# A change to a kernel

A Trainium2 kernel in raw Bass. Each change is traced through the code before it is run; then its result is given, and at the end why.

## The inputs

From the reference program:

~~~python
kernel_name = 'mk_adaln_ffn_d1_seqx_r4_4d2ea3'
~~~

The reference program's inputs, by name, type and shape:

~~~text
x: float32 [8, 256, 512]
cond_2048: float32 [8, 512]
L0_cond_W_emb: float32 [512, 1024]
L0_cond_b_emb: float32 [1024]
L0_cond_g_norm: float32 [512]
L0_cond_W_qkv: float32 [512, 1536]
L0_cond_g_q: float32 [32]
L0_cond_g_k: float32 [32]
L0_cond_W_out: float32 [512, 512]
L0_ffn_w1: float32 [1408, 512]
L0_ffn_w2: float32 [512, 1408]
L0_ffn_w3: float32 [1408, 512]
~~~

## The kernel

This version passes the check below. Parts that the changes do not touch are left out, as marked.

~~~python
from contextlib import ExitStack
import concourse.bass as bass
from concourse import mybir
F32 = mybir.dt.float32
F32R = mybir.dt.float32r
BF16 = mybir.dt.bfloat16
I32 = mybir.dt.int32
ALU = mybir.AluOpType
ACT = mybir.ActivationFunctionType
AX = mybir.AxisListType
P = 128
HEADS = 16
RMS_EPS = 1e-6
QUANT_EPS = 1e-5
MAGIC = 1.5 * 2.0**23
RSQRT_BITS = float(0x5F3759DF)
NEWTON = 13
Y_CHAIN = 6
H_CHAIN = 5
BODY_TEXT = """
    load_x 0 / stack 0 / load_res 0 / load_res 1 / modulation 0
    gate_up 0 / gate_up 1 / gate_up 2 / gate_up 3 / turn_y 1 / square_x 0 / square_x 1 / rsqrt_x 0 / rsqrt_x 1
# ... lines 23 to 38 left out
STAGES = {"A1": "load_x modulation square_x rsqrt_x norm_x turn_x qkv square_qk reduce_qk rsqrt_qk norm_qk turn_qk",
# ... lines 40 to 42 left out
AHEAD = {"A1": 1, "S": 0, "A2": 0, "F": -1, "Y": -1, "P": 0}
STAGE_OF = {name: stage for stage, names in STAGES.items() for name in names.split()}
STAGE_OF["turn_y 1"] = "Y"
BODY = [(STAGE_OF.get(item.strip(), STAGE_OF[item.split()[0]]), item.split()[0], int(item.split()[1]))
        for line in BODY_TEXT.strip().splitlines() for item in line.split("/")]
TURNED_W = [3 * p + k for p in range(12) for k in range(3 if p not in (3, 7) else 2)]
BANKS = {"scores": [0, 1], "turn_max": [0, 1], "exp": [5, 6], "pv": [2, 7], "proj": [2, 7], "turn_y": [7, 2],
         "turn_x": [4, 3], "qkv": [4, 3], "turn_qk": [4, 3],
         "gate_up": [5, 6, 7, 2, 3], "turn_h": [7, 2, 5], "out": [6, 5]}
SETUP_BANKS = [5, 6]
SETUP_USES = ([("P", "turn_cond", 0), ("P", "turn_rows", 0), ("P", "mod", 0), ("P", "mod", 1), ("P", "turn_mod", 0)],
              [("P", "total", 0)], [("P", "turn_w", n) for n in TURNED_W])
def is_use(step):
    return step[1] in BANKS and not (step[1] in ("qkv", "proj") and step[2] % 3)
BANK = {}
for _name, _banks in BANKS.items():
    for _n, _use in enumerate(u for u in BODY if u[1] == _name and is_use(u)):
        BANK[_use] = _banks[_n % len(_banks)]
for _n, _use in enumerate(u for uses in SETUP_USES for u in uses):
    BANK[_use] = SETUP_BANKS[_n % len(SETUP_BANKS)]
QK_TURNS = [k for _, name, k in BODY if name == "turn_qk"]
PER = [sum(BANK[u] == b for u in BODY if is_use(u)) for b in range(8)]
def wait(engine, semaphore, value):
    if not isinstance(value, int) or value > 0:
        engine.wait_ge(semaphore, value)
def block_ffn(nc, x, cond, w_emb, b_emb, g_norm, w_qkv, g_q, g_k, w_out, w1, w2, w3, out):
    BATCH, TOKENS, D = x.shape
    HID = w1.shape[0]
    HD = D // HEADS
    KC = D // P
    HC = HID // P
    TT = TOKENS // P
    QUADS = P // HD
    SLOTS = 8
    CHUNKS = [(0, 512), (512, 512), (1024, HID - 1024)]
# ... lines 78 to 80 left out
    with ExitStack() as ctx:
        def sb(name, shape, dt=F32):
            return ctx.enter_context(nc.sbuf_tensor(name, shape, dt))
        def sem(name):
            return ctx.enter_context(nc.semaphore(name))
        bank = [ctx.enter_context(nc.psum_tensor(f"bank{b}", [P, 512], F32)) for b in range(8)]
        full = [sem(f"full{b}") for b in range(8)]
        empty = [sem(f"empty{b}") for b in range(8)]
        ident = sb("ident", [P, P])
# ... lines 90 to 92 left out
        wqkv_hi = sb("wqkv_hi", [P, KC, 3 * D], F32R)
        wqkv_lo = sb("wqkv_lo", [P, KC, 3 * D], F32R)
        wout_hi = sb("wout_hi", [P, KC, D], F32R)
        wout_lo = sb("wout_lo", [P, KC, D], F32R)
        w1t = sb("w1t", [P, KC, HID], BF16)
        w3t = sb("w3t", [P, KC, HID], BF16)
        w2t = sb("w2t", [P, HC, D], BF16)
        rows = sb("rows", [3 * KC, P])
        cols = sb("cols", [P, 3 * KC])
        cols1 = sb("cols1", [P, KC])
        cond_t = sb("cond_t", [P, KC, BATCH])
# ... lines 104 to 107 left out
        abs_part = sb("abs_part", [P, 12])
# ... lines 109 to 119 left out
        ss_qk = sb("ss_qk", [P, TT * 2 * HEADS])
        nt_qk = sb("nt_qk", [P, 4, TT * 2 * HEADS])
        v_sb = sb("v_sb", [P, TT, D])
        stacks = sb("stacks", [P, 2, HEADS, TOKENS], F32R)
        neg_max = sb("neg_max", [P, TT, HEADS])
        max_rows = sb("max_rows", [HEADS // 2, 2, TOKENS], F32R)
        with nc.sbuf_tensor("split", [P, 2 * KC, 2, TOKENS], F32R) as split:
            pass
        probs = sb("probs", [P, SLOTS, TT, TOKENS])
        o_f = sb("o_f", [P, 2, TOKENS])
        with nc.sbuf_tensor("h_second", [P, HID], F32) as h_second:
            pass
        o_parts = sb("o_parts", [P, 2, KC, TOKENS], F32R)
        y_max = sb("y_max", [P, TT])
        y_rec = sb("y_rec", [P, TT])
# ... lines 135 to 145 left out
        both = stacks[:, :, :, :].rearrange("p s h n -> p (s h) n")
        q_stack, k_stack = stacks[:, 0, :, :], stacks[:, 1, :, :]
# ... lines 148 to 150 left out
        tanh = ffn_buf[:, 3:5, :]
        x_res = ffn_buf[:, 5:7, :]
        landing = [ffn_buf[:, 3 * n:3 * n + 3, :].rearrange("p a n -> p (a n)") for n in range(2)]
        qk_flat = qk[:, :, :, :].rearrange("p t a d -> p (t a d)")
        x_in = qk_flat[:, 0:TT * D].rearrange("p (t d) -> p t d", t=TT)
        probs_flat = probs[:, :, :, :].rearrange("p h t n -> p (h t n)")
        emb = [(probs_flat[:, 0:KC * D].rearrange("p (c n) -> p c n", n=D), 0, 0, KC),
               (probs_flat[:, KC * D:(KC + 2) * D].rearrange("p (c n) -> p c n", n=D), 1, 0, 2),
               (qk_flat[:, TT * D:(TT + 2) * D].rearrange("p (c n) -> p c n", n=D), 1, 2, KC)]
        cond_sb = o_f[0:BATCH, :, :].rearrange("p a b -> p (a b)")
        mod_sb = v_sb[0:BATCH, :, :].rearrange("p a b -> p (a b)")
        ident_made, const_made = sem("ident_made"), sem("const_made")
        rows_loaded, emb_loaded, gqk_loaded = sem("rows_loaded"), sem("emb_loaded"), sem("gqk_loaded")
        cols_ready, gqk_ready, mod_ready = sem("cols_ready"), sem("gqk_ready"), sem("mod_ready")
        w_hi_ready, w_lo_ready, eye_added = sem("w_hi_ready"), sem("w_lo_ready"), sem("eye_added")
        abs_summed, mean_chain, w_ternary = sem("abs_summed"), sem("mean_chain"), sem("w_ternary")
        stage_loaded = [sem(f"stage_loaded{n}") for n in range(2)]
        x_loaded, x_squared, x_chain, x_normed = sem("x_loaded"), sem("x_squared"), sem("x_chain"), sem("x_normed")
        mod_picked, x_hi_ready, x_lo_ready = sem("mod_picked"), sem("x_hi_ready"), sem("x_lo_ready")
        qk_squared, qk_reduced = sem("qk_squared"), sem("qk_reduced")
        qk_chain, qk_normed, split_hi_ready = sem("qk_chain"), sem("qk_normed"), sem("split_hi_ready")
# ... lines 172 to 179 left out
        def filled(use, i):
            return full[BANK[use]], uses_before(use, i) + 1
        def emptied(use, i):
            return empty[BANK[use]], uses_before(use, i)
        def drained(use, i):
            return empty[BANK[use]], uses_before(use, i) + 1
        w1_v = w1.rearrange("(c p) d -> p c d", p=P)
        w3_v = w3.rearrange("(c p) d -> p c d", p=P)
        PIECES = 2 * KC + 24
        FIRST_ABS, FIRST_TERNARY = 2 * KC, 2 * KC + 12
        def ffn_piece(p):
            k, c = divmod(p, 4)
            if k < 2:
                lo, hi = 3 * c, min(3 * c + 3, HC)
                return (w1_v, w3_v)[k][:, lo:hi, :], (hi - lo) * D, k, range(lo, hi)
            return w2[c * P:(c + 1) * P, :], HID, 2, range(c, c + 1)
        def turned(p):
            return [u for u in SETUP_USES[2] if u[2] // 3 == p]
        def piece_number(name, k):
            return {"w_qkv": 0, "w_out": KC, "w_abs": FIRST_ABS, "ternary": FIRST_TERNARY}[name] + k
        def landed(n):
            return stage_loaded[n % 2], 16 * (n // 2 + 1)
        def split_part(k, low):
            half, is_k = divmod(k, 2)
            c = KC * is_k + 2 * half
            return split[:, c:c + 2, is_k if low else 1 - is_k, :]
        def merged(steps, extra):
            mixed, n = [], 0
            for k, s in enumerate(steps):
                mixed.append(s)
                while n < len(extra) and n * len(steps) <= k * len(extra):
                    mixed.append(extra[n])
                    n += 1
            return mixed + extra[n:]
        def active(i):
            return [s for s in BODY if 0 <= i + AHEAD[s[0]] < BATCH]
        a1_only = active(-1)
        at = a1_only.index(("A1", "turn_x", 0))
        PHASES_BEFORE = [
            (-1, [("P", "vectors", 0)] + a1_only[:at] + [("P", "w_qkv", c) for c in range(KC)]
             + merged(a1_only[at:], [("P", "w_out", c) for c in range(KC)]
                      + [("P", "w_abs", p) for p in range(12)] + [("P", "sums", 0)])),
            (0, merged(active(0), [("P", "ternary", p) for p in range(12)])),
            (1, BODY)]
        LOOP = range(2, BATCH - 1)
        PHASES_AFTER = [(BATCH - 1, active(BATCH - 1)), (BATCH, active(BATCH))]
# ... lines 226 to 237 left out
        def uses_before(use, b):
            if isinstance(b, int):
                return place.get((use, b), -1)
            return b * PER[BANK[use]] + (place[use, 2] - 2 * PER[BANK[use]])
        def run(engine, step):
            for i, steps in PHASES_BEFORE:
                for stage, name, k in steps:
                    step(name, k, 0 if stage == "P" else i + AHEAD[stage])
            with engine.Fori(LOOP.start, LOOP.stop) as i:
                for stage, name, k in BODY:
                    step(name, k, i + AHEAD[stage])
            for i, steps in PHASES_AFTER:
                for stage, name, k in steps:
                    step(name, k, i + AHEAD[stage])
        @block.sync
        def _(sp):
            def load_piece(n):
                if n >= 2:
                    m = n - 2
                    if m < FIRST_ABS:
                        sp.wait_ge(w_lo_ready, m + 1)
                    elif m < FIRST_TERNARY:
                        sp.wait_ge(abs_summed, m - FIRST_ABS + 1)
                    else:
                        for use in turned(m - FIRST_TERNARY):
                            sp.wait_ge(*filled(use, 0))
                if n < KC:
                    src, width = w_qkv[n * P:(n + 1) * P, :], 3 * D
                elif n < 2 * KC:
                    src, width = w_out[(n - KC) * P:(n - KC + 1) * P, :], D
                else:
                    src, width = ffn_piece((n - 2 * KC) % 12)[:2]
                dst = landing[n % 2][:, 0:width]
                if len(src.shape) == 3:
                    dst = dst.rearrange("p (c d) -> p c d", d=D)
                sp.dma_start(dst, src).then_inc(stage_loaded[n % 2], 16)
            def address_next():
                sp.wait_ge(rows_loaded, 48)
            def step(name, k, b):
                if name == "vectors":
                    sp.dma_start(cond_sb[:, :], cond).then_inc(rows_loaded, 16)
                    sp.dma_start(rows[0:2 * KC, :], b_emb.rearrange("(c p) -> c p", p=P)).then_inc(rows_loaded, 16)
                    sp.dma_start(rows[2 * KC:3 * KC, :], g_norm.rearrange("(c p) -> c p", p=P))\
                      .then_inc(rows_loaded, 16)
                elif name == "load_x":
                    wait(sp, *filled(("A1", "turn_qk", QK_TURNS[-1]), b - 1))
                    address_next()
                    sp.dma_start(x_in[:, :, :], x_v[b]).then_inc(x_loaded, 16)
                    if isinstance(b, int) and b == 0:
                        emb_v = w_emb.rearrange("(c p) n -> p c n", p=P)
                        for dst, n, lo, hi in emb:
                            sp.dma_start(dst, emb_v[:, lo:hi, n * D:(n + 1) * D]).then_inc(emb_loaded, 16)
                        load_piece(0)
                        load_piece(1)
                        for r in range(QUADS):
                            for col, src in ((gq_col, g_q), (gk_col, g_k)):
                                sp.dma_start(col[HD * r:HD * r + HD, :], src.rearrange("(d a) -> d a", a=1))\
                                  .then_inc(gqk_loaded, 16)
                elif name in ("w_qkv", "w_out", "w_abs", "ternary"):
                    if piece_number(name, k) + 2 < PIECES:
                        load_piece(piece_number(name, k) + 2)
                elif name == "load_res":
                    wait(sp, stored[k], 16 * b)
                    address_next()
                    sp.dma_start(x_res[:, k, :], x_v[b][:, k, :]).then_inc(res_loaded[k], 16)
                elif name == "place_max":
                    sp.wait_ge(*drained(("A2", "turn_max", k), b))
                    sp.dma_start(q_stack[3 * HD:3 * HD + 1, 8 * k:8 * k + 8, :].bitcast(F32),
                                 max_rows[:, k, :].bitcast(F32)).then_inc(max_placed[k], 16)
                elif name == "store":
                    sp.wait_ge(*drained(("F", "out", k), b))
                    address_next()
                    sp.dma_start(out_v[b][:, k, :], x_res[:, k, :]).then_inc(stored[k], 16)
                elif name == "stack":
                    sp.wait_ge(*drained(("A1", "turn_qk", QK_TURNS[-1]), b))
                    for r in range(QUADS):
                        rows_of = slice(HD * r, HD * r + HD)
                        for which, part in ((0, 1), (1, 0)):
                            sp.dma_start(stacks[0:HD, which, r::QUADS, :].bitcast(F32),
                                         split[rows_of, KC * which:KC * which + KC, part, :].bitcast(F32))\
                              .then_inc(stack_loaded, 16)
                        for row in (1, 2):
                            sp.dma_start(both[HD * row:HD * row + HD, r::QUADS, :].bitcast(F32),
                                         split[rows_of, :, row - 1, :].bitcast(F32)).then_inc(stack_loaded, 16)
            run(sp, step)
            for t in range(TT):
                sp.wait_ge(stored[t], 16 * BATCH)
        STACK_DMAS = 16 * 4 * QUADS
        @block.gpsimd
        def _(pool):
            def step(name, k, b):
                if name == "vectors":
                    pool.memset(ident[:, :], 0.0).then_inc(ident_made, 1)
                    pool.wait_ge(ident_made, 1)
                    pool.affine_select(out=ident[:, :], in_=ident[:, :], compare_op=ALU.not_equal, fill=1.0,
                                       base=0, pattern=[[-1, P]], channel_multiplier=1).then_inc(ident_made, 1)
                elif name == "turn_x":
                    pool.wait_ge(x_hi_ready, 2 * b + k + 1)
                    wait(pool, *filled(("A1", "qkv", 15), b - 1))
                    pool.tensor_tensor(x_lo[:, 2 * k:2 * k + 2, :].rearrange("p c n -> p (c n)"), scratch[:, k, :],
                                       x_hi[:, 2 * k:2 * k + 2, :].rearrange("p c n -> p (c n)").bitcast(F32),
                                       ALU.subtract).then_inc(x_lo_ready, 1)
                elif name == "square_qk":
                    t, part = divmod(k, 2)
                    pool.wait_ge(*drained(("A1", "qkv", 3 * k), b))
                    if k < 2:
                        pool.wait_ge(x_lo_ready, 2 * b + 2)
                    else:
                        pool.wait_ge(qk_reduced, 4 * b + k - 1)
                    pool.tensor_tensor(scratch[:, k % 2, :], qk[:, t, part, :], qk[:, t, part, :], ALU.mult)\
                        .then_inc(qk_squared, 1)
                elif name == "norm_qk":
                    t, part = divmod(k, 2)
                    pool.wait_ge(qk_chain, NEWTON * (b + 1))
                    v = qk[:, t, part, :].rearrange("p (h d) -> p h d", d=HD)
                    r = nt_qk[:, 3, HEADS * k:HEADS * k + HEADS].unsqueeze(2).to_broadcast([P, HEADS, HD])
                    pool.tensor_tensor(v, v, r, ALU.mult).then_inc(qk_normed, 1)
                elif name == "split_o":
                    pool.wait_ge(o_hi_ready, 4 * b + k + 1)
                    wait(pool, *filled(("A2", "proj", 3), b - 1))
                    pool.tensor_tensor(o_lo[:, k, :], o_f[:, k % 2, :], o_hi[:, k, :].bitcast(F32), ALU.subtract)\
                        .then_inc(o_lo_ready, 1)
            run(pool, step)
        @block.scalar
        def _(act):
            def step(name, k, b):
# ... lines 364 to 371 left out
                        act.copy(mod_sb[:, n * D:(n + 1) * D], bank[BANK[use]][0:BATCH, :])\
                           .then_inc(empty[BANK[use]], 1)
                elif name == "w_qkv":
                    act.wait_ge(*landed(k))
                    act.copy(wqkv_hi[:, k, :], landing[k % 2]).then_inc(w_hi_ready, 1)
                elif name == "w_out":
                    act.wait_ge(eye_added, k + 1)
                    act.copy(wout_hi[:, k, :], landing[k % 2][:, 0:D]).then_inc(w_hi_ready, 1)
                elif name == "w_abs":
                    n = piece_number(name, k)
                    act.wait_ge(*landed(n))
                    piece = landing[n % 2][:, 0:ffn_piece(k)[1]]
                    act.activation(piece, piece, ACT.Abs, accum_out=abs_part[:, k:k + 1]).then_inc(abs_summed, 1)
                elif name == "ternary":
                    _, _, m, blocks = ffn_piece(k)
                    for q, use in enumerate(turned(k)):
# ... lines 388 to 392 left out
                        else:
                            lo, hi = 4 * q, min(4 * q + 4, HC)
                            dst = w2t[:, lo:hi, k % 4 * P:(k % 4 + 1) * P]
                            src = src[:, 0:(hi - lo) * P].rearrange("p (c n) -> p c n", n=P)
                        act.activation(dst, src, ACT.Identity, bias=unmagic_col[:, 0:1]).then_inc(empty[BANK[use]], 1)
                elif name == "square_x":
                    act.wait_ge(x_loaded, 16 * (b + 1))
# ... lines 400 to 484 left out
                elif name == "turn_h":
                    use, (t, q) = ("F", "turn_h", k), divmod(k, 3)
                    lo, hi = 4 * q, min(4 * q + 4, HC)
                    act.wait_ge(*filled(use, b))
                    wait(act, *(filled(("F", "out", 0), b) if t else filled(("F", "out", 1), b - 1)))
                    act.activation(h_t[:, lo:hi, :].rearrange("p c n -> p (c n)"), bank[BANK[use]][:, 0:(hi - lo) * P],
                                   ACT.Identity, bias=unmagic_col[:, 0:1]).then_inc(empty[BANK[use]], 1)
            act.wait_ge(const_made, 4)
            run(act, step)
        @block.tensor
        def _(pe):
            def split_product(dst, part, parts, start_of):
                a, w = parts
                for c in range(KC):
                    ins = pe.matmul(dst, a(c), w(c), start=(part == 0 and c == 0), stop=(part == 2 and c == KC - 1))
                return ins
            def step(name, k, b):
                if name == "vectors":
# ... lines 503 to 509 left out
                    use = ("P", "turn_rows", 0)
                    pe.transpose(bank[BANK[use]][:, 0:3 * KC], rows[:, :], ident[0:3 * KC, 0:3 * KC])\
                      .then_inc(full[BANK[use]], 1)
                    pe.wait_ge(emb_loaded, 48)
                    pe.wait_ge(*drained(("P", "turn_cond", 0), 0))
                    for n in range(2):
                        use = ("P", "mod", n)
                        wait(pe, *emptied(use, 0))
                        for piece, m, lo, hi in emb:
                            for c in range(lo, hi if m == n else lo):
                                ins = pe.matmul(bank[BANK[use]][0:BATCH, :], cond_t[:, c, :], piece[:, c - lo, :],
                                                start=(c == 0), stop=(c == KC - 1))
                        ins.then_inc(full[BANK[use]], 1)
                    use = ("P", "turn_mod", 0)
                    pe.wait_ge(*drained(("P", "mod", 0), 0))
# ... lines 525 to 529 left out
                    ins.then_inc(full[BANK[use]], 1)
                elif name == "sums":
                    use = ("P", "total", 0)
                    pe.wait_ge(abs_summed, 12)
                    wait(pe, *emptied(use, 0))
                    pe.matmul(bank[BANK[use]][:, 0:12], ones[:, :], abs_part[:, :], start=True, stop=True)\
                      .then_inc(full[BANK[use]], 1)
                elif name == "ternary":
                    n = piece_number(name, k)
                    m = ffn_piece(k)[2]
                    pe.wait_ge(w_ternary, 2 * (k + 1))
                    for q, use in enumerate(turned(k)):
                        wait(pe, *emptied(use, 0))
                        blocks = range(4) if m < 2 else range(min(4, HC - 4 * q))
                        for c in blocks:
                            ins = pe.transpose(bank[BANK[use]][:, c * P:(c + 1) * P],
                                               landing[n % 2][:, (4 * q + c) * P:(4 * q + c + 1) * P], ident[:, :])
                        ins.then_inc(full[BANK[use]], 1)
                elif name == "turn_x":
                    use = ("A1", "turn_x", k)
# ... lines 550 to 557 left out
                elif name == "qkv":
# ... lines 559 to 561 left out
                    if part == 0:
                        wait(pe, *emptied(use, b))
                        if n == 0:
                            pe.wait_ge(x_hi_ready, 2 * (b + 1))
                            if isinstance(b, int) and b == 0:
                                pe.wait_ge(w_hi_ready, KC)
                    if n == 0 and part == 1 and isinstance(b, int) and b == 0:
                        pe.wait_ge(w_lo_ready, KC)
# ... lines 570 to 606 left out
                elif name == "exp":
                    use = ("A2", "exp", k)
                    if k % 8 == 0:
                        pe.wait_ge(max_placed[k // 8], 16 * (b + 1))
                    wait(pe, *emptied(use, b))
                    for t in range(TT):
                        ins = pe.matmul(bank[BANK[use]][:, t * TOKENS:(t + 1) * TOKENS],
                                        k_stack[0:3 * HD + 1, k, t * P:(t + 1) * P], q_stack[0:3 * HD + 1, k, :],
                                        start=True, stop=True)
                    ins.then_inc(full[BANK[use]], 1)
                elif name == "pv":
                    use = ("A2", "pv", k)
                    if k == 0:
                        pe.wait_ge(*drained(("A1", "qkv", 15), b))
                    pe.wait_ge(*drained(("A2", "exp", 4 * k + 2), b))
                    pe.wait_ge(*drained(("A2", "exp", 4 * k + 3), b))
# ... lines 623 to 654 left out
                elif name == "gate_up":
# ... lines 656 to 658 left out
                    if m == 0:
                        pe.wait_ge(*drained(("Y" if t else "A2", "turn_y", t), b))
                        if isinstance(b, int) and b == 0 and t == 0:
                            pe.wait_ge(*drained(turned(11)[-1], 0))
                    wait(pe, *emptied(use, b))
                    for c in range(KC):
# ... lines 665 to 679 left out
                    for c in range(HC):
                        ins = pe.matmul(bank[BANK[use]][:, :], h_t[:, c, :], w2t[:, c, :], start=(c == 0), stop=(c == HC - 1))
                    ins.then_inc(full[BANK[use]], 1)
            pe.wait_ge(const_made, 4)
            run(pe, step)
        @block.vector
        def _(dve):
# ... lines 687 to 706 left out
            def step(name, k, b):
                if name == "vectors":
# ... lines 709 to 711 left out
                    dve.wait_ge(*drained(use, 0))
                    dve.tensor_scalar(cols1[:, :], cols[:, 0:KC], 1.0, None, ALU.add).then_inc(cols_ready, 1)
                    dve.wait_ge(cols_ready, 1)
                    use = ("P", "turn_mod", 0)
# ... lines 716 to 723 left out
                elif name == "modulation":
                    if isinstance(b, int) and b == 0:
                        dve.wait_ge(*drained(("P", "turn_mod", 0), 0))
                        dve.wait_ge(gqk_loaded, 32 * QUADS)
                        dve.scalar_tensor_tensor(out=gqk[:, :], in0=gq_col[:, :], scalar=float(HD) ** -0.5,
                                                 in1=gk_col[:, :], op0=ALU.mult, op1=ALU.mult).then_inc(gqk_ready, 1)
                    wait(dve, *drained(("A1", "turn_x", 1), b - 1))
                    dve.tensor_copy(mod_cur[:, :], mod_all[:, b, :]).then_inc(mod_picked, 1)
                elif name == "w_qkv":
                    dve.wait_ge(w_hi_ready, k + 1)
                    dve.tensor_tensor(wqkv_lo[:, k, :], landing[k % 2], wqkv_hi[:, k, :].bitcast(F32), ALU.subtract)\
                       .then_inc(w_lo_ready, 1)
                elif name == "w_out":
                    dve.wait_ge(*landed(piece_number(name, k)))
                    diag = landing[k % 2][:, k * P:(k + 1) * P]
                    dve.tensor_tensor(diag, diag, ident[:, :], ALU.add).then_inc(eye_added, 1)
                    dve.wait_ge(w_hi_ready, KC + k + 1)
                    dve.tensor_tensor(wout_lo[:, k, :], landing[k % 2][:, 0:D], wout_hi[:, k, :].bitcast(F32), ALU.subtract)\
                       .then_inc(w_lo_ready, 1)
                elif name == "sums":
                    use = ("P", "total", 0)
                    dve.wait_ge(*filled(use, 0))
                    dve.tensor_reduce(w_sum[:, :], bank[BANK[use]][:, 0:12].rearrange("p (m c) -> p m c", c=4),
                                      AX.X, ALU.add).then_inc(empty[BANK[use]], 1)
                    dve.wait_ge(*drained(use, 0))
                    dve.tensor_scalar(w_mean[:, :], w_sum[:, :], 1.0 / (HID * D), QUANT_EPS, ALU.mult, ALU.max)\
                       .then_inc(mean_chain, 1)
                    dve.wait_ge(mean_chain, 1)
                    dve.reciprocal(w_scale[:, :], w_mean[:, :]).then_inc(mean_chain, 1)
                    dve.tensor_scalar(w_cst[:, 0:1], w_mean[:, 0:1], 0.5 / 127.0, None, ALU.mult)
                    dve.tensor_scalar(w_cst[:, 1:3], w_mean[:, 1:3], 1.0 / 127.0, None, ALU.mult).then_inc(mean_chain, 1)
                    dve.wait_ge(mean_chain, 3)
                elif name == "ternary":
                    n = piece_number(name, k)
                    _, width, m, _ = ffn_piece(k)
                    piece = landing[n % 2][:, 0:width]
                    dve.wait_ge(*landed(n))
                    dve.tensor_scalar(piece, piece, w_scale[:, m:m + 1], MAGIC, ALU.mult, ALU.add).then_inc(w_ternary, 1)
                    dve.wait_ge(w_ternary, 2 * k + 1)
                    dve.tensor_scalar(piece, piece, MAGIC + 1.0, MAGIC - 1.0, ALU.min, ALU.max).then_inc(w_ternary, 1)
                elif name == "rsqrt_x":
                    if k == 0:
# ... lines 766 to 773 left out
                elif name == "turn_x":
                    dve.wait_ge(*drained(("A1", "turn_x", k), b))
                    wait(dve, *filled(("A1", "qkv", 15), b - 1))
                    dve.tensor_copy(x_hi[:, 2 * k:2 * k + 2, :].rearrange("p c n -> p (c n)"), scratch[:, k, :])\
                       .then_inc(x_hi_ready, 1)
# ... lines 779 to 849 left out
                elif name == "round_h":
# ... lines 851 to 854 left out
                    dve.tensor_reduce(h_max[:, col], h_f[k], AX.X, ALU.max,
                                      apply_absolute_value=True).then_inc(h_chain, 1)
                    dve.wait_ge(h_chain, base + 1)
                    dve.tensor_scalar(h_max[:, col], h_max[:, col], y_gu[:, col], QUANT_EPS, ALU.mult, ALU.max)\
# ... lines 859 to 866 left out
                elif name == "out":
# ... lines 868 to 871 left out
                    dve.scalar_tensor_tensor(out=x_res[:, k, :], in0=bank[BANK[use]][:, :], scalar=h_out[:, k:k + 1],
                                             in1=x_res[:, k, :], op0=ALU.mult, op1=ALU.add)\
                       .then_inc(empty[BANK[use]], 1)
            dve.memset(magic_col[:, :], MAGIC).then_inc(const_made, 1)
            dve.memset(unmagic_col[:, :], -MAGIC).then_inc(const_made, 1)
            dve.memset(ones[:, :], 1.0).then_inc(const_made, 1)
            dve.memset(k_stack[3 * HD:3 * HD + 1, :, :].bitcast(F32), 1.0).then_inc(const_made, 1)
            run(dve, step)
_INS = ["x", "cond_2048", "L0_cond_W_emb", "L0_cond_b_emb", "L0_cond_g_norm", "L0_cond_W_qkv", "L0_cond_g_q",
        "L0_cond_g_k", "L0_cond_W_out", "L0_ffn_w1", "L0_ffn_w2", "L0_ffn_w3"]
def kernel(**inputs):
# ... lines 883 to 888 left out
    for name in _INS:
        a = _np.ascontiguousarray(inputs[name])
        arrays[f"in_{name}"] = a
        aps[name] = nc.dram_tensor(f"in_{name}", a.shape, _mybir.dt.from_np(a.dtype), kind="ExternalInput").ap()
    out = nc.dram_tensor("out_0", inputs["x"].shape, _mybir.dt.float32, kind="ExternalOutput").ap()
# ... lines 894 to 899 left out
~~~

## The check

Each version is built for the chip and then run in the instruction-level simulator with its race detector on. The run must end, and the outputs must be finite and agree with the reference within bounds. A version can fail by a data race, a semaphore race, a deadlock, NaN or inf, wrong values, a read of memory that it has not written, or a refusal by the build. The simulator fills memory that was never written with NaN and refuses most reads of bytes that still belong to an earlier tile.

## Change 1, to the kernel above

~~~diff
--- before.py
+++ after.py
@@ -94,8 +94,7 @@
         wqkv_lo = sb("wqkv_lo", [P, KC, 3 * D], F32R)
         wout_hi = sb("wout_hi", [P, KC, D], F32R)
         wout_lo = sb("wout_lo", [P, KC, D], F32R)
-        w1t = sb("w1t", [P, KC, HID], BF16)
-        w3t = sb("w3t", [P, KC, HID], BF16)
+        w13t = sb("w13t", [P, 2, KC, HID], BF16)
         w2t = sb("w2t", [P, HC, D], BF16)
         rows = sb("rows", [3 * KC, P])
         cols = sb("cols", [P, 3 * KC])
@@ -120,14 +119,20 @@
         ss_qk = sb("ss_qk", [P, TT * 2 * HEADS])
         nt_qk = sb("nt_qk", [P, 4, TT * 2 * HEADS])
         v_sb = sb("v_sb", [P, TT, D])
+        with nc.sbuf_tensor("raw_stacks", [P, 5, 3 * D], F32) as raw_stacks:
+            pass
         stacks = sb("stacks", [P, 2, HEADS, TOKENS], F32R)
         neg_max = sb("neg_max", [P, TT, HEADS])
         max_rows = sb("max_rows", [HEADS // 2, 2, TOKENS], F32R)
         with nc.sbuf_tensor("split", [P, 2 * KC, 2, TOKENS], F32R) as split:
             pass
+        with nc.sbuf_tensor("raw_probs", [P, 2, 3 * D], F32) as raw_probs:
+            pass
         probs = sb("probs", [P, SLOTS, TT, TOKENS])
         o_f = sb("o_f", [P, 2, TOKENS])
         with nc.sbuf_tensor("h_second", [P, HID], F32) as h_second:
+            pass
+        with nc.sbuf_tensor("raw_o", [P, 3 * D], F32) as raw_o:
             pass
         o_parts = sb("o_parts", [P, 2, KC, TOKENS], F32R)
         y_max = sb("y_max", [P, TT])
@@ -151,20 +156,30 @@
         tanh = ffn_buf[:, 3:5, :]
         x_res = ffn_buf[:, 5:7, :]
         landing = [ffn_buf[:, 3 * n:3 * n + 3, :].rearrange("p a n -> p (a n)") for n in range(2)]
+        w1t, w3t = w13t[:, 0, :, :], w13t[:, 1, :, :]
+        w13_flat = w13t[:, :, :, :].rearrange("p m c n -> p (m c n)").bitcast(F32)
+        w2_flat = w2t[:, :, :].rearrange("p c n -> p (c n)").bitcast(F32)
+        w_emb_sb = w13_flat[:, 0:KC * 2 * D].rearrange("p (c n) -> p c n", n=2 * D)
+        raw = ([w13_flat[:, KC * 2 * D:], w2_flat[:, 0:3 * D], raw_probs[:, 0, :], raw_probs[:, 1, :]]
+               + [raw_stacks[:, n, :] for n in range(5)] + [raw_o[:, :]] + landing)
+        QKV_PLACE = [10, 11, 9, 8]
+        wqkv_raw = [raw[p] for p in QKV_PLACE]
+        wout_raw = [landing[c % 2][:, c // 2 * D:(c // 2 + 1) * D] for c in range(KC)]
+        junk = w1t.rearrange("p c n -> p (c n)")
         qk_flat = qk[:, :, :, :].rearrange("p t a d -> p (t a d)")
         x_in = qk_flat[:, 0:TT * D].rearrange("p (t d) -> p t d", t=TT)
-        probs_flat = probs[:, :, :, :].rearrange("p h t n -> p (h t n)")
-        emb = [(probs_flat[:, 0:KC * D].rearrange("p (c n) -> p c n", n=D), 0, 0, KC),
-               (probs_flat[:, KC * D:(KC + 2) * D].rearrange("p (c n) -> p c n", n=D), 1, 0, 2),
-               (qk_flat[:, TT * D:(TT + 2) * D].rearrange("p (c n) -> p c n", n=D), 1, 2, KC)]
         cond_sb = o_f[0:BATCH, :, :].rearrange("p a b -> p (a b)")
         mod_sb = v_sb[0:BATCH, :, :].rearrange("p a b -> p (a b)")
         ident_made, const_made = sem("ident_made"), sem("const_made")
         rows_loaded, emb_loaded, gqk_loaded = sem("rows_loaded"), sem("emb_loaded"), sem("gqk_loaded")
         cols_ready, gqk_ready, mod_ready = sem("cols_ready"), sem("gqk_ready"), sem("mod_ready")
         w_hi_ready, w_lo_ready, eye_added = sem("w_hi_ready"), sem("w_lo_ready"), sem("eye_added")
-        abs_summed, mean_chain, w_ternary = sem("abs_summed"), sem("mean_chain"), sem("w_ternary")
-        stage_loaded = [sem(f"stage_loaded{n}") for n in range(2)]
+        abs_summed = [sem("abs_summed_act"), sem("abs_summed_dve")]
+        mean_chain, w_ternary = sem("mean_chain"), sem("w_ternary")
+        raw_loaded = [sem(f"raw_loaded{p}") for p in range(12)]
+        ones_row_made = sem("ones_row_made")
+        wqkv_loaded = [sem(f"wqkv_loaded{c}") for c in range(KC)]
+        wout_loaded = [sem(f"wout_loaded{c}") for c in range(KC)]
         x_loaded, x_squared, x_chain, x_normed = sem("x_loaded"), sem("x_squared"), sem("x_chain"), sem("x_normed")
         mod_picked, x_hi_ready, x_lo_ready = sem("mod_picked"), sem("x_hi_ready"), sem("x_lo_ready")
         qk_squared, qk_reduced = sem("qk_squared"), sem("qk_reduced")
@@ -185,8 +200,6 @@
             return empty[BANK[use]], uses_before(use, i) + 1
         w1_v = w1.rearrange("(c p) d -> p c d", p=P)
         w3_v = w3.rearrange("(c p) d -> p c d", p=P)
-        PIECES = 2 * KC + 24
-        FIRST_ABS, FIRST_TERNARY = 2 * KC, 2 * KC + 12
         def ffn_piece(p):
             k, c = divmod(p, 4)
             if k < 2:
@@ -195,10 +208,6 @@
             return w2[c * P:(c + 1) * P, :], HID, 2, range(c, c + 1)
         def turned(p):
             return [u for u in SETUP_USES[2] if u[2] // 3 == p]
-        def piece_number(name, k):
-            return {"w_qkv": 0, "w_out": KC, "w_abs": FIRST_ABS, "ternary": FIRST_TERNARY}[name] + k
-        def landed(n):
-            return stage_loaded[n % 2], 16 * (n // 2 + 1)
         def split_part(k, low):
             half, is_k = divmod(k, 2)
             c = KC * is_k + 2 * half
@@ -213,13 +222,14 @@
             return mixed + extra[n:]
         def active(i):
             return [s for s in BODY if 0 <= i + AHEAD[s[0]] < BATCH]
-        a1_only = active(-1)
-        at = a1_only.index(("A1", "turn_x", 0))
+        first = active(-1)
+        at, turns = first.index(("A1", "turn_x", 0)), first.index(("A1", "turn_qk", 0))
         PHASES_BEFORE = [
-            (-1, [("P", "vectors", 0)] + a1_only[:at] + [("P", "w_qkv", c) for c in range(KC)]
-             + merged(a1_only[at:], [("P", "w_out", c) for c in range(KC)]
-                      + [("P", "w_abs", p) for p in range(12)] + [("P", "sums", 0)])),
-            (0, merged(active(0), [("P", "ternary", p) for p in range(12)])),
+            (-1, [("P", "vectors", 0)] + first[:at] + [("P", "w_qkv", c) for c in range(KC)]
+             + merged(first[at:turns], [("P", "w_abs", p) for p in range(12)] + [("P", "sums", 0)])
+             + [("P", "ternary", p) for p in range(9)] + [("P", "ones_row", 0)] + first[turns:]
+             + [("P", "ternary", p) for p in range(9, 12)]),
+            (0, merged(active(0), [("P", "w_out", c) for c in range(KC)])),
             (1, BODY)]
         LOOP = range(2, BATCH - 1)
         PHASES_AFTER = [(BATCH - 1, active(BATCH - 1)), (BATCH, active(BATCH))]
@@ -251,26 +261,12 @@
                     step(name, k, i + AHEAD[stage])
         @block.sync
         def _(sp):
-            def load_piece(n):
-                if n >= 2:
-                    m = n - 2
-                    if m < FIRST_ABS:
-                        sp.wait_ge(w_lo_ready, m + 1)
-                    elif m < FIRST_TERNARY:
-                        sp.wait_ge(abs_summed, m - FIRST_ABS + 1)
-                    else:
-                        for use in turned(m - FIRST_TERNARY):
-                            sp.wait_ge(*filled(use, 0))
-                if n < KC:
-                    src, width = w_qkv[n * P:(n + 1) * P, :], 3 * D
-                elif n < 2 * KC:
-                    src, width = w_out[(n - KC) * P:(n - KC + 1) * P, :], D
-                else:
-                    src, width = ffn_piece((n - 2 * KC) % 12)[:2]
-                dst = landing[n % 2][:, 0:width]
+            def load_raw(p):
+                src, width = ffn_piece(p)[:2]
+                dst = raw[p][:, 0:width]
                 if len(src.shape) == 3:
                     dst = dst.rearrange("p (c d) -> p c d", d=D)
-                sp.dma_start(dst, src).then_inc(stage_loaded[n % 2], 16)
+                sp.dma_start(dst, src).then_inc(raw_loaded[p], 16)
             def address_next():
                 sp.wait_ge(rows_loaded, 48)
             def step(name, k, b):
@@ -284,18 +280,21 @@
                     address_next()
                     sp.dma_start(x_in[:, :, :], x_v[b]).then_inc(x_loaded, 16)
                     if isinstance(b, int) and b == 0:
-                        emb_v = w_emb.rearrange("(c p) n -> p c n", p=P)
-                        for dst, n, lo, hi in emb:
-                            sp.dma_start(dst, emb_v[:, lo:hi, n * D:(n + 1) * D]).then_inc(emb_loaded, 16)
-                        load_piece(0)
-                        load_piece(1)
+                        sp.dma_start(w_emb_sb, w_emb.rearrange("(c p) n -> p c n", p=P)).then_inc(emb_loaded, 16)
+                        for c in range(KC):
+                            sp.dma_start(wqkv_raw[c], w_qkv[c * P:(c + 1) * P, :]).then_inc(wqkv_loaded[c], 16)
                         for r in range(QUADS):
                             for col, src in ((gq_col, g_q), (gk_col, g_k)):
                                 sp.dma_start(col[HD * r:HD * r + HD, :], src.rearrange("(d a) -> d a", a=1))\
                                   .then_inc(gqk_loaded, 16)
-                elif name in ("w_qkv", "w_out", "w_abs", "ternary"):
-                    if piece_number(name, k) + 2 < PIECES:
-                        load_piece(piece_number(name, k) + 2)
+                        for p in range(8):
+                            load_raw(p)
+                elif name == "w_qkv":
+                    sp.wait_ge(w_lo_ready, k + 1)
+                    load_raw(QKV_PLACE[k])
+                elif name == "w_out":
+                    sp.wait_ge(*filled(turned(10 + k % 2)[-1], 0))
+                    sp.dma_start(wout_raw[k], w_out[k * P:(k + 1) * P, :]).then_inc(wout_loaded[k], 16)
                 elif name == "load_res":
                     wait(sp, stored[k], 16 * b)
                     address_next()
@@ -309,6 +308,9 @@
                     address_next()
                     sp.dma_start(out_v[b][:, k, :], x_res[:, k, :]).then_inc(stored[k], 16)
                 elif name == "stack":
+                    if isinstance(b, int) and b == 0:
+                        for p in range(4, 9):
+                            sp.wait_ge(*filled(turned(p)[-1], 0))
                     sp.wait_ge(*drained(("A1", "turn_qk", QK_TURNS[-1]), b))
                     for r in range(QUADS):
                         rows_of = slice(HD * r, HD * r + HD)
@@ -326,7 +328,11 @@
         @block.gpsimd
         def _(pool):
             def step(name, k, b):
-                if name == "vectors":
+                if name == "ones_row":
+                    for p in range(4, 9):
+                        pool.wait_ge(*filled(turned(p)[-1], 0))
+                    pool.memset(k_stack[3 * HD:3 * HD + 1, :, :].bitcast(F32), 1.0).then_inc(ones_row_made, 1)
+                elif name == "vectors":
                     pool.memset(ident[:, :], 0.0).then_inc(ident_made, 1)
                     pool.wait_ge(ident_made, 1)
                     pool.affine_select(out=ident[:, :], in_=ident[:, :], compare_op=ALU.not_equal, fill=1.0,
@@ -372,16 +378,19 @@
                         act.copy(mod_sb[:, n * D:(n + 1) * D], bank[BANK[use]][0:BATCH, :])\
                            .then_inc(empty[BANK[use]], 1)
                 elif name == "w_qkv":
-                    act.wait_ge(*landed(k))
-                    act.copy(wqkv_hi[:, k, :], landing[k % 2]).then_inc(w_hi_ready, 1)
+                    act.wait_ge(wqkv_loaded[k], 16)
+                    act.copy(wqkv_hi[:, k, :], wqkv_raw[k]).then_inc(w_hi_ready, 1)
                 elif name == "w_out":
                     act.wait_ge(eye_added, k + 1)
-                    act.copy(wout_hi[:, k, :], landing[k % 2][:, 0:D]).then_inc(w_hi_ready, 1)
+                    act.copy(wout_hi[:, k, :], wout_raw[k]).then_inc(w_hi_ready, 1)
                 elif name == "w_abs":
-                    n = piece_number(name, k)
-                    act.wait_ge(*landed(n))
-                    piece = landing[n % 2][:, 0:ffn_piece(k)[1]]
-                    act.activation(piece, piece, ACT.Abs, accum_out=abs_part[:, k:k + 1]).then_inc(abs_summed, 1)
+                    if k % 2 == 0:
+                        width = ffn_piece(k)[1]
+                        act.wait_ge(raw_loaded[k], 16)
+                        half = k // 2 % 2
+                        wait(act, abs_summed[0], k // 2 - 1)
+                        act.activation(junk[:, half * 3 * D:half * 3 * D + width], raw[k][:, 0:width], ACT.Abs,
+                                       accum_out=abs_part[:, k:k + 1]).then_inc(abs_summed[0], 1)
                 elif name == "ternary":
                     _, _, m, blocks = ffn_piece(k)
                     for q, use in enumerate(turned(k)):
@@ -489,7 +498,7 @@
                     wait(act, *(filled(("F", "out", 0), b) if t else filled(("F", "out", 1), b - 1)))
                     act.activation(h_t[:, lo:hi, :].rearrange("p c n -> p (c n)"), bank[BANK[use]][:, 0:(hi - lo) * P],
                                    ACT.Identity, bias=unmagic_col[:, 0:1]).then_inc(empty[BANK[use]], 1)
-            act.wait_ge(const_made, 4)
+            act.wait_ge(const_made, 3)
             run(act, step)
         @block.tensor
         def _(pe):
@@ -510,15 +519,14 @@
                     use = ("P", "turn_rows", 0)
                     pe.transpose(bank[BANK[use]][:, 0:3 * KC], rows[:, :], ident[0:3 * KC, 0:3 * KC])\
                       .then_inc(full[BANK[use]], 1)
-                    pe.wait_ge(emb_loaded, 48)
+                    pe.wait_ge(emb_loaded, 16)
                     pe.wait_ge(*drained(("P", "turn_cond", 0), 0))
                     for n in range(2):
                         use = ("P", "mod", n)
                         wait(pe, *emptied(use, 0))
-                        for piece, m, lo, hi in emb:
-                            for c in range(lo, hi if m == n else lo):
-                                ins = pe.matmul(bank[BANK[use]][0:BATCH, :], cond_t[:, c, :], piece[:, c - lo, :],
-                                                start=(c == 0), stop=(c == KC - 1))
+                        for c in range(KC):
+                            ins = pe.matmul(bank[BANK[use]][0:BATCH, :], cond_t[:, c, :],
+                                            w_emb_sb[:, c, n * D:(n + 1) * D], start=(c == 0), stop=(c == KC - 1))
                         ins.then_inc(full[BANK[use]], 1)
                     use = ("P", "turn_mod", 0)
                     pe.wait_ge(*drained(("P", "mod", 0), 0))
@@ -530,12 +538,12 @@
                     ins.then_inc(full[BANK[use]], 1)
                 elif name == "sums":
                     use = ("P", "total", 0)
-                    pe.wait_ge(abs_summed, 12)
+                    for n in range(2):
+                        pe.wait_ge(abs_summed[n], 6)
                     wait(pe, *emptied(use, 0))
                     pe.matmul(bank[BANK[use]][:, 0:12], ones[:, :], abs_part[:, :], start=True, stop=True)\
                       .then_inc(full[BANK[use]], 1)
                 elif name == "ternary":
-                    n = piece_number(name, k)
                     m = ffn_piece(k)[2]
                     pe.wait_ge(w_ternary, 2 * (k + 1))
                     for q, use in enumerate(turned(k)):
@@ -543,7 +551,7 @@
                         blocks = range(4) if m < 2 else range(min(4, HC - 4 * q))
                         for c in blocks:
                             ins = pe.transpose(bank[BANK[use]][:, c * P:(c + 1) * P],
-                                               landing[n % 2][:, (4 * q + c) * P:(4 * q + c + 1) * P], ident[:, :])
+                                               raw[k][:, (4 * q + c) * P:(4 * q + c + 1) * P], ident[:, :])
                         ins.then_inc(full[BANK[use]], 1)
                 elif name == "turn_x":
                     use = ("A1", "turn_x", k)
@@ -608,6 +616,8 @@
                     use = ("A2", "exp", k)
                     if k % 8 == 0:
                         pe.wait_ge(max_placed[k // 8], 16 * (b + 1))
+                        if isinstance(b, int) and b == 0 and k == 0:
+                            pe.wait_ge(ones_row_made, 1)
                     wait(pe, *emptied(use, b))
                     for t in range(TT):
                         ins = pe.matmul(bank[BANK[use]][:, t * TOKENS:(t + 1) * TOKENS],
@@ -680,7 +690,7 @@
                     for c in range(HC):
                         ins = pe.matmul(bank[BANK[use]][:, :], h_t[:, c, :], w2t[:, c, :], start=(c == 0), stop=(c == HC - 1))
                     ins.then_inc(full[BANK[use]], 1)
-            pe.wait_ge(const_made, 4)
+            pe.wait_ge(const_made, 3)
             run(pe, step)
         @block.vector
         def _(dve):
@@ -731,15 +741,20 @@
                     dve.tensor_copy(mod_cur[:, :], mod_all[:, b, :]).then_inc(mod_picked, 1)
                 elif name == "w_qkv":
                     dve.wait_ge(w_hi_ready, k + 1)
-                    dve.tensor_tensor(wqkv_lo[:, k, :], landing[k % 2], wqkv_hi[:, k, :].bitcast(F32), ALU.subtract)\
+                    dve.tensor_tensor(wqkv_lo[:, k, :], wqkv_raw[k], wqkv_hi[:, k, :].bitcast(F32), ALU.subtract)\
                        .then_inc(w_lo_ready, 1)
                 elif name == "w_out":
-                    dve.wait_ge(*landed(piece_number(name, k)))
-                    diag = landing[k % 2][:, k * P:(k + 1) * P]
+                    dve.wait_ge(wout_loaded[k], 16)
+                    diag = wout_raw[k][:, k * P:(k + 1) * P]
                     dve.tensor_tensor(diag, diag, ident[:, :], ALU.add).then_inc(eye_added, 1)
                     dve.wait_ge(w_hi_ready, KC + k + 1)
-                    dve.tensor_tensor(wout_lo[:, k, :], landing[k % 2][:, 0:D], wout_hi[:, k, :].bitcast(F32), ALU.subtract)\
+                    dve.tensor_tensor(wout_lo[:, k, :], wout_raw[k], wout_hi[:, k, :].bitcast(F32), ALU.subtract)\
                        .then_inc(w_lo_ready, 1)
+                elif name == "w_abs":
+                    if k % 2 == 1:
+                        dve.wait_ge(raw_loaded[k], 16)
+                        dve.tensor_reduce(abs_part[:, k:k + 1], raw[k][:, 0:ffn_piece(k)[1]], AX.X, ALU.add,
+                                          apply_absolute_value=True).then_inc(abs_summed[1], 1)
                 elif name == "sums":
                     use = ("P", "total", 0)
                     dve.wait_ge(*filled(use, 0))
@@ -754,10 +769,8 @@
                     dve.tensor_scalar(w_cst[:, 1:3], w_mean[:, 1:3], 1.0 / 127.0, None, ALU.mult).then_inc(mean_chain, 1)
                     dve.wait_ge(mean_chain, 3)
                 elif name == "ternary":
-                    n = piece_number(name, k)
                     _, width, m, _ = ffn_piece(k)
-                    piece = landing[n % 2][:, 0:width]
-                    dve.wait_ge(*landed(n))
+                    piece = raw[k][:, 0:width]
                     dve.tensor_scalar(piece, piece, w_scale[:, m:m + 1], MAGIC, ALU.mult, ALU.add).then_inc(w_ternary, 1)
                     dve.wait_ge(w_ternary, 2 * k + 1)
                     dve.tensor_scalar(piece, piece, MAGIC + 1.0, MAGIC - 1.0, ALU.min, ALU.max).then_inc(w_ternary, 1)
@@ -875,7 +888,6 @@
             dve.memset(magic_col[:, :], MAGIC).then_inc(const_made, 1)
             dve.memset(unmagic_col[:, :], -MAGIC).then_inc(const_made, 1)
             dve.memset(ones[:, :], 1.0).then_inc(const_made, 1)
-            dve.memset(k_stack[3 * HD:3 * HD + 1, :, :].bitcast(F32), 1.0).then_inc(const_made, 1)
             run(dve, step)
 _INS = ["x", "cond_2048", "L0_cond_W_emb", "L0_cond_b_emb", "L0_cond_g_norm", "L0_cond_W_qkv", "L0_cond_g_q",
         "L0_cond_g_k", "L0_cond_W_out", "L0_ffn_w1", "L0_ffn_w2", "L0_ffn_w3"]
~~~

### Trace

1. Hunks, in order.
- `w1t`, `w3t` become halves of `w13t`.
- `raw_stacks`, `raw_probs`, `raw_o` are freed at once and lie under `stacks`, `probs`, `o_parts`.
- New views: `w_emb_sb`, `raw[0..11]`, `wqkv_raw`, `wout_raw`, `junk`. New semaphores: `abs_summed[2]`, `raw_loaded[12]`, `ones_row_made`, `wqkv_loaded`, `wout_loaded`.
- `piece_number` and `landed` are removed.
- Phase -1 holds `w_abs`, `sums`, `ternary` 0..8, `ones_row`, `turn_qk`, `ternary` 9..11. `w_out` moves to phase 0.
- SP: `load_raw`, one `w_emb` DMA, four `w_qkv` DMAs, new waits in `w_qkv`, `w_out`, `stack`.
- Pool: `ones_row` memset.
- ACT: new sources; even `w_abs` pieces write `junk`; `const_made` 3.
- PE: `emb_loaded` 16, `abs_summed[n]` 6, `raw[k]`, `ones_row_made`.
- DVE: odd `w_abs` pieces; `ternary` loses its load wait; the `k_stack` memset goes.

2. Sizes. `turned` and `range(4)` give KC=4, D=512, HD=32. `TURNED_W` gives pieces 3 and 7 two blocks, so HC=11 and HID=1408. The shape of `x`, [8, 256, 512], gives TOKENS=256, and `TT = TOKENS // P` gives TT=2. `w13_flat` holds 2·4·1408/2 = 5632 floats. `w_emb_sb` is floats 0..4095, and `raw[0]` is 4096..5631, which is 1536 = 3·D wide as piece 0 needs. `w1t` covers floats 0..2815 and `w3t` covers 2816..5631, so `raw[0]` lies in `w3t` at bf16 2560..5631. `raw[1]` is the first 1536 of the 2816 floats of `w2t`.

3. Do the overlays fit? `raw_stacks` is 30720 B under `stacks` at 32768 B. `raw_probs` is 12288 B under `probs` at 16384 B. `raw_o` is 6144 B under `o_parts` at 8192 B. `split` (16384 B) is freed before `raw_probs` is declared, so it starts at the same address: `split`, `raw_probs` and `probs` share bytes. `h_second`, `raw_o` and `o_parts` do likewise. Live space does not grow. The change adds 2+12+1+4+4 semaphores and removes 3, a net 20; the Trainium skill ("Trainium Kernel Development and Optimization") gives 256 per core.

4. `junk` against `w_emb_sb`. `junk[:, 0:3072]` is floats 0..1535, which PE reads in the `mod` matmuls. ACT's `vectors` step copies `mod_sb` out of those banks before any `w_abs`. Its wait lies in lines left out. The `filled` increment rides on the last matmul, and matmuls complete in order, so a drain of `mod` 1 follows every read of `w_emb_sb`. Among the Abs writes: k=0 uses half 0 and k=2 uses half 1, both with no wait. k=4 uses half 0 and waits `abs_summed[0]` ≥ 1. k=10 uses half 1 and waits ≥ 4. With k=0,2,4,6 counted in turn, 4 means k=6, the last writer of half 1, is done. The count ends at 6 on each semaphore, matching `pe.wait_ge(abs_summed[n], 6)`.

5. Loads of `raw`. Pieces 0..7 load in `load_x` 0 into untouched bytes. `wqkv_raw` is `raw[10]`, `raw[11]`, `raw[9]`, `raw[8]`. Each is reloaded after `sp.wait_ge(w_lo_ready, k + 1)`. DVE's subtract k waited `w_hi_ready` k+1, so both readers have finished. Each of these DMAs has its own semaphore with one increment of 16. `emb_loaded` has one DMA, and its wait is 16.

6. DVE `ternary` without a load wait. It follows `sums`, where DVE waits `filled(total)`. That matmul waited for all twelve absolute sums, and each sum waited `raw_loaded[k]`. So all loads and all Abs reads precede the in-place rewrite. The `abs_part` columns are disjoint per k. The Abs no longer overwrites the piece, so the signed values remain for `ternary`.

7. ACT's `ternary` writes against raw pieces still in use. Pieces 0..3 write `w1t`, which overlaps only `junk` and `w_emb_sb`; PE's transposes come after `sums`, so those are finished. Pieces 4..7 write `w3t` over `raw[0]`. ACT's drain of piece 4 follows PE's transposes of piece 4, which complete after those of piece 0. Pieces 8..11 write `w2t` over `raw[1]`, and the same PE order closes it. The drain's wait is in lines 388 to 392, left out.

8. Does `turn_qk` write `split` while `raw[2]` and `raw[3]` are still read? `first[turns:]` is placed after `ternary` 0..8. PE's `turn_qk` transposes come after its transposes of pieces 2 and 3, so any drain of a `turn_qk` bank follows those reads. The writers of `split` are left out. One further question is whether a second, low-part writer waits on the first; `split_hi_ready` exists for that pairing. `probs` is first written from `exp` drains in phase 0, later still on PE.

9. `stacks` over `raw[4..8]`. Pool's memset writes partition 96 of `k_stack` after `filled(turned(p)[-1], 0)` for p=4..8. The SP `stack` DMAs at b=0 carry the same five waits and write partitions 0..95. `place_max` writes partition 96 of `q_stack`, after a `turn_max` drain that lies behind the scores. PE's `exp` 0 waits `ones_row_made` 1 before reading row 96 under the name `stacks`. ACT's and PE's `const_made` 3 matches the three remaining memsets.

10. `raw[9]` under `o_parts`. `ternary` 9 lies in phase -1 on PE, and the `o_hi`/`o_lo` writes follow `pv` in phase 0, behind it on PE.

11. `w_out` into `landing`. k=0 and 2 use `landing[0]` = `raw[10]`, columns 0..511 and 512..1023, and wait for piece 10's last transpose. k=1 and 3 use `landing[1]` and wait for piece 11's. The four regions are disjoint. `landing` spans `ffn_buf` rows 0..5; the regions are rows 0, 3, 1, 4. Row 5 is both `x_res[:, 0, :]` and columns 1024..1535 of `raw[11]`, of which PE reads up to 1407.

12. Does `load_res` 0 for b=0 overwrite `raw[11]`? Its waits are `stored[0]` at 0, which is skipped, and `rows_loaded`. The `STAGES` line that places `load_res` is left out. `x_res` is consumed in `("F", "out", k)`, and a stage F step first runs in phase 1. By then SP has passed `w_out` 1 and 3, with `filled(turned(11)[-1], 0)`. Even in phase 0, `merged` puts `w_out` 0 right after the first step, but piece 11's wait comes later, so this placement matters and the printed lines do not settle it. `tanh` (rows 3, 4) is written after `gate_up`, behind `proj` on PE. The `proj` wait on `w_lo_ready` is left out; the counts still run to 2·KC.

13. Cycles. SP's `w_qkv` wait needs ACT's and DVE's `w_qkv` k, which need only DMAs already issued. ACT's `w_abs` 8 and 10 need loads issued in those SP steps. Pool's `ones_row` needs PE's `ternary` 8, which needs nothing later from Pool. In phase 0, DVE and ACT wait on `w_out` k at the same list position as SP, and SP's wait is met in phase -1. Bank order follows `place`, which is left out; all setup uses on banks 5 and 6 now fall in phase -1 in list order.

14. Weighing. No printed line shows a certain fault. Possible faults are a race on row 5 (step 12) and a refusal over the overlaid names. The riskiest new access is the reuse of `stacks` over `raw[4..8]`, closed by `sp.wait_ge(*filled(turned(p)[-1], 0))` and Pool's twin of that line. The forecast is a pass.

Verdict before the run: it passes the check (chance of passing: 66 in 100).

### Result

The version failed with a data race.

~~~text
RaceCondition: Serialization hazard (Pool instruction with Q7 core 6 writing SBUF partitions 96-111 then Pool instruction with Q7 core 0 writing SBUF partitions 96-111): the earlier instruction is Pool instruction #17 and engine Pool is only synchronized with Pool instructions through #13 when the current instruction issues; two Q7 cores both reading, or both writing, the same 16 SBUF partitions at the same time can corrupt data and hang the Pool engine (seen on trn2 hardware). Make the Pool engine wait for the earlier instruction's completion before it issues the current one.
Earlier instruction:
I-313 :  PL TensorTensor wait:S[qk_chain]>=13 out=[dt.float32@qk_set+1536:[[2048, 128], [1, 512]]] in=[dt.float32@qk_set+1536:[[2048, 128], [1, 512]], dt.float32@nt_qk_set+240:[[256, 128], [1, 16], [0, 32]]] op=AluOpType.mult  update:S[qk_normed]++1
Current instruction:
I-319 :  PL Memset wait:S[full5]>=16 out=[dt.float32@stacks_set+790528:[[8192, 1], [1, 4096]]] mode=Const constant=1065353216  update:S[ones_row_made]++1
~~~

## Trying a fix

The message names two Pool writes of partitions 96-111. The earlier is `norm_qk` 3: `nt_qk` offset 3·64 + 16·3 = 240, `qk` offset 1536. It spans 128 partitions, so core 6 writes 96-111. The current one is the change's `ones_row` memset, whose one-partition operand starts at 96, so core 0 serves it. Its waits, such as `full5` ≥ 16, cover PE's transposes and not `norm_qk` 3; Pool knows its own work through #13, likely the last `square_qk`. Different bytes do not help. The memset needs `qk_normed` at 4, one increment from each of b=0's four `norm_qk` steps. The same slip follows it: the next `turn_x` or `split_o` uses core 6 on 96-111 with no wait for the memset. A wait on `ones_row_made` closes that side. Both fit beside the memset, the only printed Pool compute instruction starting off partition 0.

~~~diff
--- before.py
+++ after.py
@@ -332,5 +332,7 @@
                     for p in range(4, 9):
                         pool.wait_ge(*filled(turned(p)[-1], 0))
+                    pool.wait_ge(qk_normed, 4)
                     pool.memset(k_stack[3 * HD:3 * HD + 1, :, :].bitcast(F32), 1.0).then_inc(ones_row_made, 1)
+                    pool.wait_ge(ones_row_made, 1)
                 elif name == "vectors":
                     pool.memset(ident[:, :], 0.0).then_inc(ident_made, 1)
~~~

Pool now waits for its four `norm_qk` writes before the memset, and for the memset before any later Pool work. Neither wait can close a cycle: both counts come from Pool instructions already issued. Later `qk_normed` increments follow the wait. The count 4 fails only if left-out lines place a `norm_qk` after `ones_row`, which is unlikely. The larger risk is a hidden second fault, such as the `proj` wait against the moved `w_out`, or row 5 of `ffn_buf`. Chance of passing: 82 in 100.

The patched version passed the check.

The run confirms that the two waits pass the check; the patched version was not run on a chip. They cure the fault and give up only overlap around one memset. The wait on `ones_row_made` was not tested alone. "`turn_x` or `split_o`" having "no wait for the memset" is too broad: `split_o` waits `o_hi_ready`, likely behind `exp` 0, which waits `ones_row_made`. DVE, the memset's former engine, is another place; that was not tried.

## Why change 1 failed

The message's own rule decides the case: two Q7 cores must not both write the same 16 partitions at once, even where the bytes differ. The Trainium skill ("GPSIMD Engine Reference") says that consecutive Pool instructions are no barrier between cores. Before the change the memset ran on DVE ahead of all steps, so Pool had no one-partition instruction at all.

The message reports corruption and hangs on trn2. Whether PE's waits leave an overlap on a chip was not run.

The trace in hindsight. Step 9 visited the memset: "Pool's memset writes partition 96 of `k_stack` after `filled(turned(p)[-1], 0)` for p=4..8." It checked PE's reads of `raw[4..8]` and the reader in `exp`, and did not ask for an order against the Pool instructions before and after it. Step 13 looked at the same step for cycles only. Step 14 called the reuse of `stacks` closed and named row 5 and the overlaid names as possible faults, so it left out Pool against itself. Its "closed" held for PE's reads of the raw pieces, not for Pool against itself, and its forecast of a pass was wrong.

No step listed the memset's neighbours on Pool. The printed code points to the earlier one, though the order of `BODY` is partly left out: Pool's `step` has no `ternary` branch, and no printed Pool wait names `qk_normed`. A one-partition memset starting at 96 among 128-partition operations called for that question.

The sizes of steps 2 to 4 recount correctly. The row 5 suspicion of step 12 showed no second fault: the patched version leaves those lines unchanged and passes.

To carry over. When an instruction is moved onto Pool and starts at another partition than the Pool instructions before and after it, check that a wait or an explicit drain on Pool orders it against them, even where the tensors differ. The memset's waits on PE's semaphores did not count as that order here, since PE had not waited for the `norm_qk` writes.
